# A change to a kernel

A Trainium2 kernel in Tile for eight cores. Each change is traced through the code before it is run; then its result is given, and at the end why.

## The inputs

From the reference program:

~~~python
kernel_name = 'mk_flamingo_gated_d1_seqx_r4_434a43'
~~~

The reference program's inputs, by name, type and shape, before any split over the cores:

~~~text
x: bfloat16 [2, 1024, 256]
ctx_1024: bfloat16 [2, 64, 256]
mask_1x1xSxS2_fk1: bfloat16 [1, 1, 1024, 64]
g_xattn: bfloat16 [1]
g_ffn: bfloat16 [1]
L0_xattn_Wq: bfloat16 [256, 256]
L0_xattn_bq: bfloat16 [256]
L0_xattn_Wk: bfloat16 [256, 256]
L0_xattn_bk: bfloat16 [256]
L0_xattn_Wv: bfloat16 [256, 256]
L0_xattn_bv: bfloat16 [256]
L0_xattn_Wo: bfloat16 [256, 256]
L0_xattn_bo: bfloat16 [256]
L0_ffn_W_fc: bfloat16 [1024, 256]
L0_ffn_b_fc: bfloat16 [1024]
L0_ffn_A_fc: bfloat16 [16, 256]
L0_ffn_B_fc: bfloat16 [1024, 16]
L0_ffn_W_proj: bfloat16 [256, 1024]
L0_ffn_b_proj: bfloat16 [256]
L0_ffn_A_proj: bfloat16 [16, 1024]
L0_ffn_B_proj: bfloat16 [256, 16]
~~~

## The kernel

This version passes the check below.

~~~python
import numpy as np
import ml_dtypes
import concourse.bass as bass
import concourse.tile as tile
from concourse import mybir
from concourse.libnrt import get_dma_mask_from_physical
from concourse.replica_groups import logical_to_physical_core_id, CoreAddress
BF = mybir.dt.bfloat16
F16 = mybir.dt.float16
F32 = mybir.dt.float32
ACTF = mybir.ActivationFunctionType
ALU = mybir.AluOpType
AX = mybir.AxisListType
ET = mybir.EngineType
MAGIC = 1536.0
NEG4 = -4.0e9
SEQ = ("core_b", "hbm")
def input_shard_spec():
    return {
        "x": ("core_a", SEQ, None),
        "ctx_1024": ("core_a", None, None),
        "mask_1x1xSxS2_fk1": (None, None, SEQ, None),
    }
def _consts():
    p = np.arange(128)
    ident = np.eye(128, dtype=np.float32)
    gmask = p[:, None] // 16 == np.arange(8)[None, :]
    hmask = (p[:, None] % 64) // 16 == np.arange(4)[None, :]
    return np.concatenate([ident, gmask, hmask], 1).astype(ml_dtypes.bfloat16)
def kernel(tc: tile.TileContext, ins: dict, outs: list) -> None:
    nc = tc.nc
    ins = {k: v[tuple(slice(None) for _ in v.shape)] for k, v in ins.items()}
    out = outs[0][:, :, :].flatten_outer_dims()
    cnp = _consts()
    cdram = nc.inline_tensor(cnp, name="kconst")
    with (
        tc.sbuf_pool(name="sb", bufs=1) as sb,
        tc.psum_pool(name="psa", bufs=6) as psa,
        tc.psum_pool(name="psb", bufs=2) as psb,
    ):
        _n = [0]
        def S(shape, dt, name):
            return sb.tile(shape, dt, name=name)
        def bank(pool, tag, shape, dt):
            _n[0] += 1
            full = pool.tile([128, 512 if dt == F32 else 1024], dt, name=f"{tag}{_n[0]}", tag=tag)
            n = int(np.prod(shape[1:]))
            ap = full[0 : shape[0], 0:n]
            if len(shape) == 3:
                ap = ap.rearrange("p (a b) -> p a b", a=shape[1])
            return ap
        def PA(shape=(128, 512), dt=F32):
            return bank(psa, "pa", shape, dt)
        def PP(shape=(128, 512), dt=F32):
            return bank(psb, "pp", shape, dt)
        def mm(out_, lhsT, rhs, start=False, stop=False):
            nc.tensor.matmul(out_, lhsT, rhs, start=start, stop=stop)
        const = S([128, cnp.shape[1]], BF, "const")
        x_sb = S([128, 2, 256], BF, "x_sb")
        ctx = S([128, 256], BF, "ctx")
        mask = S([128, 2, 64], BF, "mask")
        wq = S([128, 2, 256], BF, "wq")
        wk = S([128, 2, 256], BF, "wk")
        wv = S([128, 2, 256], BF, "wv")
        wo = S([128, 2, 256], BF, "wo")
        wf = S([128, 8, 256], BF, "wf")
        wp = S([128, 2, 1024], BF, "wp")
        wsh = S([128, 2, 256], BF, "wsh")
        every = S([2, 8], BF, "every")
        bq = S([128, 128], BF, "bq")
        bk = S([128, 128], BF, "bk")
        bv = S([128, 256], BF, "bv")
        bo = S([128, 256], BF, "bo")
        bf = S([128, 128], BF, "bf")
        bp = S([128, 256], BF, "bp")
        af = S([128, 256], BF, "af")
        bfc = S([128, 8, 16], BF, "bfc")
        ap_ = S([128, 1024], BF, "ap")
        bpj = S([128, 2, 16], BF, "bpj")
        gates = S([128, 2], BF, "gates")
        ones = S([128, 128], BF, "ones")
        warm = S([128, 512], BF, "warm")
        eps = S([128, 1], F32, "eps")
        vb = S([128, 8, 34], BF, "vb")
        bpm = S([128, 2, 128], BF, "bpm")
        qm = S([128, 4, 256], BF, "qm")
        km = S([128, 4, 4, 64], BF, "km")
        ctxT = S([128, 2, 2, 64], BF, "ctxT")
        id16 = S([128, 128], F16, "id16")
        tg = S([128, 2], F32, "tg")
        ident = const[:, 0:128]
        gmask = const[:, 128:136]
        hmask = const[:, 136:140]
        w2 = lambda n: ins[n].rearrange("(h p) o -> p h o", p=128)
        row = lambda n: ins[n].rearrange("(a o) -> a o", a=1)
        hp = lambda n: ins[n].rearrange("(h p) -> h p", p=128)
        nc.scalar.preload_act_table_set("natural_log_exp_and_others")
        nc.vector.memset(warm[:], 0.0)
        nc.vector.memset(bk[:], 0.0)
        nc.vector.memset(bq[:], 0.0)
        nc.vector.memset(ctx[64:128, :], 0.0)
        nc.vector.memset(bv[:], 0.0)
        nc.vector.memset(eps[:], 1e-5)
        nc.vector.memset(ones[:], 1.0)
        nc.vector.memset(vb[:], 0.0)
        nc.vector.memset(vb[0:64, :, 32:33], 1.0)
        nc.vector.memset(vb[64:128, :, 33:34], 1.0)
        nc.vector.memset(bo[:], 0.0)
        nc.vector.memset(ap_[:], 0.0)
        nc.vector.memset(bpm[:], 0.0)
        nc.vector.memset(bf[:], 0.0)
        nc.vector.memset(bp[:], 0.0)
        nc.sync.dma_start(x_sb[:], ins["x"][0].rearrange("(t p) d -> p t d", p=128))
        nc.scalar.dma_start(const[:], cdram[:, :])
        nc.sync.dma_start(ctx[0:64, :], ins["ctx_1024"][0])
        pid = nc.sync.partition_id()
        nc.scalar.dma_start(wk[:], w2("L0_xattn_Wk"))
        nc.scalar.dma_start(wq[:], w2("L0_xattn_Wq"))
        m0 = ins["mask_1x1xSxS2_fk1"][0, 0].rearrange("(t p) k -> p t k", p=128)
        nc.scalar.dma_start(mask[:], m0)
        nc.sync.dma_start(wsh[:, 0, :], ins["L0_ffn_W_fc"][bass.ds(pid * 128, 128), :])
        nc.sync.dma_start(
            wsh[:, 1, :], ins["L0_ffn_W_proj"][bass.ds(pid * 32, 32), :].rearrange("r (a c) -> r a c", a=4)
        )
        nc.sync.dma_start(wv[:], w2("L0_xattn_Wv"))
        nc.sync.dma_start(wf[:], ins["L0_ffn_W_fc"].rearrange("(b p) i -> p b i", p=128))
        nc.sync.dma_start(bo[0:1, :], row("L0_xattn_bo"))
        nc.sync.dma_start(wo[:], w2("L0_xattn_Wo"))
        nc.sync.dma_start(wp[:], ins["L0_ffn_W_proj"].rearrange("(b p) f -> p b f", p=128))
        nc.sync.dma_start(ap_[0:32, :], ins["L0_ffn_A_proj"].unsqueeze(0).to_broadcast([2, 16, 1024]))
        nc.sync.dma_start(bp[0:1, :], row("L0_ffn_b_proj"))
        nc.sync.dma_start(bf[0:8, :], ins["L0_ffn_b_fc"].rearrange("(b p) -> b p", p=128))
        res = {}
        fsc = {}
        def layernorm(src, t, tag):
            st = S([128, 6], F32, f"st{tag}{t}")
            mv = S([128, 2], F32, f"mv{tag}{t}")
            rs = S([128, 1], F32, f"rs{tag}{t}")
            xn = S([128, 256], BF, f"xn{tag}{t}")
            nc.vector.bn_stats(st[:], src)
            yield
            nc.vector.bn_aggr(mv[:], st[:])
            nc.scalar.activation(rs[:], mv[:, 1:2], ACTF.Ln, bias=eps[:])
            yield
            res["ln", t] = nc.scalar.activation(rs[:], rs[:], ACTF.Exp, scale=-0.5)
            yield
            nc.vector.tensor_scalar(xn[:], src, mv[:, 0:1], rs[:], op0=ALU.subtract, op1=ALU.mult)
            pt = PA((128, 2, 128), BF)
            for h in range(2):
                nc.tensor.transpose(pt[:, h, :], xn[:, h * 128 : (h + 1) * 128], ident)
            yield
            xT = S([128, 2, 128], BF, f"xT{tag}{t}")
            if tag == "a":
                nc.scalar.copy(xT[:], pt)
            else:
                nc.vector.tensor_scalar(xT[:], pt, fsc["f"][0], None, op0=ALU.mult)
            res[tag, t] = xT
            yield
        def keys():
            pc = PA((128, 2, 128), BF)
            for h in range(2):
                nc.tensor.transpose(pc[:, h, :], ctx[:, h * 128 : (h + 1) * 128], ident)
            yield
            nc.vector.tensor_copy(ctxT[:], pc[:, :, 0:64].unsqueeze(2).to_broadcast([128, 2, 2, 64]))
            yield
            pk3 = PA((128, 2, 64))
            mm(pk3, bk[:], ident[:, 0:2].unsqueeze(2).to_broadcast([128, 2, 64]), start=True)
            for h in range(2):
                for c in range(2):
                    mm(pk3[:, h], wk[:, c, h * 128 : (h + 1) * 128], ctxT[:, c, 0, :], stop=(h == 1 and c == 1))
            yield
            for q in range(2):
                b = 64 * q
                nc.vector.tensor_tensor(
                    km[b : b + 64, q::2],
                    pk3[b : b + 64].unsqueeze(2).to_broadcast([64, 2, 4, 64]),
                    hmask[b : b + 64].unsqueeze(1).unsqueeze(3).to_broadcast([64, 2, 4, 64]),
                    op=ALU.mult,
                )
                yield
        def neg_block(base, gs):
            nc.vector.tensor_scalar(
                km[base : base + 64, gs::2],
                ident[base : base + 64, base : base + 64].unsqueeze(1).unsqueeze(1).to_broadcast([64, 2, 4, 64]),
                NEG4, None, op0=ALU.mult,
            )
        def maskrows():
            pm = PA((128, 2, 128), BF)
            for t in range(2):
                for b in (0, 64):
                    nc.tensor.transpose(pm[b : b + 64, t, :], mask[:, t], ident)
            yield
            for t in range(2):
                for base, gs in ((64, 0), (0, 1)):
                    nc.scalar.copy(
                        qm[base : base + 64, gs::2, t * 128 : (t + 1) * 128],
                        pm[base : base + 64, t].unsqueeze(1).to_broadcast([64, 2, 128]),
                    )
                yield
        def values():
            pv = PA((128, 256))
            mm(pv, ones[:], bv[:], start=True)
            for c in range(2):
                mm(pv, ctxT[:, c].rearrange("p a k -> p (a k)"), wv[:, c, :], stop=(c == 1))
            yield
            for q in range(2):
                b = 64 * q
                nc.scalar.copy(
                    vb[b : b + 64, :, 16 * q : 16 * q + 16],
                    pv[b : b + 64].rearrange("p (j q d) -> p j q d", q=2, d=16)[:, :, q, :],
                )
            yield
        def tanh_gates():
            nc.scalar.activation(tg[:], gates[:], ACTF.Exp, scale=2.0)
            yield
            nc.vector.tensor_scalar(tg[:], tg[:], 1.0, None, op0=ALU.add)
            yield
            nc.vector.reciprocal(tg[:], tg[:])
            yield
            nc.vector.tensor_scalar(tg[:], tg[:], -2.0, 1.0, op0=ALU.mult, op1=ALU.add)
            yield
        def attention(t):
            tok = slice(t * 128, (t + 1) * 128)
            yield from layernorm(x_sb[:, t, :], t, "a")
            xT = res["a", t]
            pq3 = PA((128, 2, 128))
            mm(pq3, bq[:], ident[:, 0:2].unsqueeze(2).to_broadcast([128, 2, 128]), start=True)
            for h in range(2):
                for c in range(2):
                    mm(pq3[:, h], wq[:, c, h * 128 : (h + 1) * 128], xT[:, c, :], stop=(h == 1 and c == 1))
            yield
            nc.scalar.copy(qm[64:128, 1::2, tok], pq3[64:128])
            nc.vector.tensor_copy(qm[0:64, 0::2, tok], pq3[0:64])
            yield
            nm = S([128, 16], BF, f"nm{t}")
            pT = S([128, 8, 128], BF, f"pT{t}")
            pst = {}
            for c in range(2):
                ps = PA()
                for g2 in range(2):
                    g = 2 * c + g2
                    mm(
                        ps[:, g2 * 256 : (g2 + 1) * 256], qm[:, g, tok], km[:, g].rearrange("p a k -> p (a k)"),
                        start=(g2 == 0), stop=(g2 == 1),
                    )
                nc.vector.tensor_reduce(
                    nm[:, c * 8 : (c + 1) * 8], ps.rearrange("p (h k) -> p h k", k=64),
                    axis=AX.X, op=ALU.max, negate=True,
                )
                pst[c] = PA()
                for j in range(4):
                    mm(
                        pst[c][:, j * 128 : (j + 1) * 128],
                        km[:, 2 * c + j // 2, 2 * (j % 2) : 2 * (j % 2) + 2].rearrange("p a k -> p (a k)"),
                        qm[:, 2 * c + j // 2, tok], start=(j == 0),
                    )
                yield
            po = PA((128, 8, 34))
            for c in range(2):
                for j in range(4):
                    for q in range(2):
                        h0 = c * 8 + 2 * j + q
                        mm(
                            pst[c][64 * q : 64 * q + 64, j * 128 : (j + 1) * 128],
                            nm[:, h0 : h0 + 1].to_broadcast([128, 64]), ident, stop=(j == 3),
                        )
                nc.scalar.activation(
                    pT[:, c * 4 : (c + 1) * 4, :], pst[c].rearrange("p (j q) -> p j q", j=4), ACTF.Exp, scale=0.25
                )
                yield
            for j in range(8):
                mm(po[:, j], pT[:, j, :], vb[:, j, :], start=(j == 0), stop=(j == 7))
            rc = S([128, 8, 2], F32, f"rc{t}")
            nc.vector.reciprocal(rc[:], po[:, :, 32:34])
            yield
            at = S([128, 256], BF, f"at{t}")
            nc.vector.tensor_tensor(
                at[:].rearrange("p (j q d) -> p j q d", q=2, d=16),
                po[:, :, 0:32].rearrange("p j (q d) -> p j q d", q=2),
                rc[:].unsqueeze(3).to_broadcast([128, 8, 2, 16]), op=ALU.mult,
            )
            yield
            pw = PA((128, 256))
            mm(pw, ones[:], bo[:], start=True)
            pt = PA((128, 2, 128), BF)
            for h in range(2):
                nc.tensor.transpose(pt[:, h, :], at[:, h * 128 : (h + 1) * 128], ident)
            aT = S([128, 2, 128], BF, f"aT{t}")
            nc.scalar.copy(aT[:], pt)
            yield
            for h in range(2):
                mm(pw, aT[:, h, :], wo[:, h, :], stop=(h == 1))
            x1t = S([128, 256], F32, f"x1{t}")
            res["x1", t] = x1t
            nc.vector.scalar_tensor_tensor(x1t[:], pw, tg[:, 0:1], x_sb[:, t, :], op0=ALU.mult, op1=ALU.add)
            yield
            yield from layernorm(x1t[:], t, "b")
        def absmax():
            am = S([128, 2], BF, "am")
            nc.vector.tensor_reduce(am[:], wsh[:], axis=AX.X, op=ALU.max, apply_absolute_value=True)
            yield
            p1 = PP((2, 128), BF)
            nc.tensor.transpose(p1, am[:], ident)
            yield
            m1 = S([2, 1], BF, "m1")
            nc.vector.tensor_reduce(m1[:], p1, axis=AX.X, op=ALU.max)
            with tc.collective(replica_groups=[list(range(8))], shared_outs=[every[:]], sems=1) as cc:
                (sem,) = cc.sems
                ev = every[:].unsqueeze(2)
                cc.remote_dma_broadcast_einops(ev, m1[:], remote_sem=sem, repeat="R p f -> S p R f")
                cc.wait_inc(sem, 16, acquire=[every[:]])
            yield
        def scales():
            dg = S([2, 2, 8], BF, "dg")
            nc.vector.tensor_tensor(
                dg[:], every[:].unsqueeze(1).to_broadcast([2, 2, 8]),
                ident[0:2, 0:2].unsqueeze(2).to_broadcast([2, 2, 8]), op=ALU.mult,
            )
            p2 = PP((128, 2, 8))
            mm(p2, ones[0:2, :], dg[:], start=True, stop=True)
            yield
            wmax = S([128, 2], F32, "wmax")
            sc = S([128, 2], F32, "sc")
            inv = S([128, 2], F32, "inv")
            inv2 = S([128, 2], F32, "inv2")
            nc.vector.tensor_reduce(wmax[:], p2, axis=AX.X, op=ALU.max)
            yield
            nc.vector.tensor_scalar(sc[:], wmax[:], 1.0 / 127.0, None, op0=ALU.mult)
            yield
            nc.vector.reciprocal(inv[:], sc[:])
            yield
            nc.vector.tensor_scalar(inv2[:], inv[:], 2.0, None, op0=ALU.mult)
            for k, tag in enumerate("fp"):
                fsc[tag] = tuple(v[:, k : k + 1] for v in (sc, inv, inv2))
            yield
        def evacuate(eng, dst, src):
            if eng:
                nc.scalar.activation(dst, src, ACTF.Copy, bias=-MAGIC)
            else:
                nc.vector.tensor_scalar(dst, src, -MAGIC, None, op0=ALU.add)
        wfT = S([128, 2, 1024], BF, "wfT")
        wpT = S([128, 8, 256], BF, "wpT")
        btm = S([128, 8, 128], BF, "btm")
        pbt = S([128, 128], BF, "pbt")
        pbp = S([32, 128], BF, "pbp")
        gmf = S([32, 2], F32, "gmf")
        afs = S([128, 256], BF, "afs")
        q16 = S([128, 8, 256], F16, "q16")
        p16 = S([128, 2, 1024], F16, "p16")
        tgp = S([128, 1], F32, "tgp")
        bps = S([128, 256], BF, "bps")
        def lora():
            p = PP((128, 128), BF)
            nc.tensor.transpose(p, bfc[:].rearrange("p b r -> p (b r)"), ident)
            yield
            nc.scalar.copy(pbt[:], p)
            nc.gpsimd.tensor_tensor(
                btm[:], pbt[:].unsqueeze(1).to_broadcast([128, 8, 128]),
                gmask.unsqueeze(2).to_broadcast([128, 8, 128]), op=ALU.mult,
            )
            yield
            p = PP((32, 128), BF)
            nc.tensor.transpose(p, bpj[:].rearrange("p b r -> p (b r)"), ident)
            yield
            nc.scalar.copy(pbp[:], p)
            nc.gpsimd.tensor_copy(gmf[:], gmask[0:32, 0:2])
            yield
        def scaled_small():
            psc, pinv, pinv2 = fsc["p"]
            nc.gpsimd.tensor_scalar(afs[:], af[:], fsc["f"][2], 0.0, op0=ALU.mult, op1=ALU.add)
            for u in range(2):
                d = p16[:, :, 512 * u : 512 * u + 512]
                nc.gpsimd.tensor_scalar(d, wp[:, :, 512 * u : 512 * u + 512], pinv, MAGIC, op0=ALU.mult, op1=ALU.add)
            for ob in range(2):
                nc.gpsimd.tensor_scalar(
                    bpm[0:32, ob, :], pbp[:], pinv2[0:32], gmf[:, ob : ob + 1], op0=ALU.mult, op1=ALU.mult
                )
            nc.gpsimd.tensor_scalar(bps[:], bp[:], pinv, 0.0, op0=ALU.mult, op1=ALU.add)
            yield
            nc.vector.tensor_tensor(tgp[:], psc, tg[:, 1:2], op=ALU.mult)
            yield
        def prep_f():
            sc, inv, inv2 = fsc["f"]
            for u in range(2):
                d = q16[:, 4 * u : 4 * u + 4]
                nc.vector.tensor_scalar(d, wf[:, 4 * u : 4 * u + 4], inv, MAGIC, op0=ALU.mult, op1=ALU.add)
                yield
                nc.vector.tensor_scalar(d, d, MAGIC + 127, MAGIC - 128, op0=ALU.min, op1=ALU.max)
                yield
            for u in range(2):
                for ih in range(2):
                    pw = PP()
                    mm(
                        pw, afs[:, ih * 128 : (ih + 1) * 128],
                        btm[:, 4 * u : 4 * u + 4].rearrange("p b q -> p (b q)"), start=True,
                    )
                    for b in range(4):
                        mm(
                            pw[:, b * 128 : (b + 1) * 128], q16[:, 4 * u + b, ih * 128 : (ih + 1) * 128], id16[:],
                            stop=(b == 3),
                        )
                    yield
                    evacuate(u == 0 or ih == 0, wfT[:, ih, u * 512 : (u + 1) * 512], pw)
                    yield
        def prep_p():
            for u in range(2):
                d = p16[:, :, 512 * u : 512 * u + 512]
                nc.vector.tensor_scalar(d, d, MAGIC + 127, MAGIC - 128, op0=ALU.min, op1=ALU.max)
                yield
            for u in range(4):
                pw = PP()
                for b in range(2):
                    fb = 2 * u + b
                    for ob in range(2):
                        mm(
                            pw[:, b * 256 + ob * 128 : b * 256 + (ob + 1) * 128],
                            p16[:, ob, fb * 128 : (fb + 1) * 128], id16[:], start=(b == 0 and ob == 0),
                        )
                for b in range(2):
                    fb = 2 * u + b
                    mm(
                        pw[:, b * 256 : (b + 1) * 256], ap_[:, fb * 128 : (fb + 1) * 128],
                        bpm[:].rearrange("p b q -> p (b q)"), stop=(b == 1),
                    )
                yield
                evacuate(u % 2, wpT[:, 2 * u : 2 * u + 2, :].rearrange("p b o -> p (b o)"), pw)
                yield
        ot = {}
        def ffn(t):
            gT = S([128, 8, 128], BF, f"gT{t}")
            for c in range(2):
                ph = PA()
                mm(
                    ph.rearrange("p (b q) -> p b q", b=4), bf[:],
                    ident[:, 4 * c : 4 * c + 4].unsqueeze(2).to_broadcast([128, 4, 128]), start=True,
                )
                for b in range(4):
                    fb = 4 * c + b
                    for ih in range(2):
                        mm(
                            ph[:, b * 128 : (b + 1) * 128], wfT[:, ih, fb * 128 : (fb + 1) * 128],
                            res["b", t][:, ih, :], stop=(b == 3 and ih == 1),
                        )
                nc.scalar.activation(
                    gT[:, c * 4 : (c + 1) * 4, :], ph.rearrange("p (b q) -> p b q", b=4), ACTF.Gelu
                )
                yield
            py = PA((128, 256))
            mm(py, ones[:], bps[:], start=True)
            for fb in range(8):
                mm(py, gT[:, fb, :], wpT[:, fb, :], stop=(fb == 7))
            o = S([128, 256], BF, f"o{t}")
            nc.vector.scalar_tensor_tensor(o[:], py, tgp[:], res["x1", t][:], op0=ALU.mult, op1=ALU.add)
            ot[t] = o
            yield
        pwarm = PA()
        def heat(n):
            for _ in range(n):
                mm(pwarm, warm[:, 0:128], warm[:], start=True, stop=True)
        class Steps:
            def __init__(self, gen):
                self.gen, self.done = gen, 0
            def __call__(self, upto):
                while self.done < upto:
                    next(self.gen)
                    self.done += 1
        with tc.manual_schedule(engines={ET.PE, ET.Activation, ET.DVE, ET.Pool}):
            for t, n in ((bk, "k"), (bq, "q")):
                nc.gpsimd.dma_start(t[0:2, :], hp(f"L0_xattn_b{n}"))
            nc.gpsimd.dma_start(bfc[:], ins["L0_ffn_B_fc"].rearrange("(b p) r -> p b r", p=128))
            nc.gpsimd.dma_start(bv[0:1, :], row("L0_xattn_bv"))
            nc.gpsimd.dma_start(bpj[:], ins["L0_ffn_B_proj"].rearrange("(b p) r -> p b r", p=128))
            nc.gpsimd.dma_start(gates[:, 0:1], row("g_xattn").to_broadcast([128, 1]))
            nc.gpsimd.dma_start(gates[:, 1:2], row("g_ffn").to_broadcast([128, 1]))
            nc.gpsimd.dma_start(af[:], ins["L0_ffn_A_fc"].unsqueeze(0).to_broadcast([8, 16, 256]))
            a0, a1 = Steps(attention(0)), Steps(attention(1))
            ky, mk, vl, gt = Steps(keys()), Steps(maskrows()), Steps(values()), Steps(tanh_gates())
            lo, ab, sl = Steps(lora()), Steps(absmax()), Steps(scales())
            ss, wfp, wpp = Steps(scaled_small()), Steps(prep_f()), Steps(prep_p())
            f0, f1 = Steps(ffn(0)), Steps(ffn(1))
            heat(6)
            a0(1), a1(1)
            ky(1)
            a0(2), a1(2)
            a0(3), a1(3)
            neg_block(64, 0)
            ky(2)
            heat(1)
            ky(3)
            a0(4), a1(4)
            neg_block(0, 1)
            ky(4)
            a0(5)
            mk(1)
            a0(6)
            a1(5)
            mk(2)
            a0(7)
            ky(5)
            a1(6)
            lo(1)
            mk(3)
            a1(7)
            lo(2)
            ab(1)
            a0(8)
            a0(9)
            ab(2)
            a1(8)
            ab(3)
            vl(2)
            a0(10)
            nc.vector.tensor_copy(id16[:], ident)
            gt(1)
            a1(9)
            a0(11)
            lo(4)
            gt(4)
            sl(1)
            a1(10)
            a0(12)
            a1(11)
            sl(2)
            a0(13)
            sl(5)
            ss(2)
            wfp(1)
            a0(14)
            a1(12)
            wfp(2)
            a1(13)
            wfp(3)
            a0(15)
            wfp(5)
            a1(14)
            wfp(6)
            a0(16)
            wfp(7)
            a1(15)
            a0(17)
            wfp(8)
            a0(18), a1(16)
            wpp(1)
            wfp(9)
            a1(17)
            wfp(10)
            a1(18)
            a0(19)
            wfp(11)
            a1(19)
            a0(20)
            wpp(3)
            a1(20)
            wfp(12)
            wpp(4)
            wpp(5)
            f0(1)
            wpp(7)
            f0(2)
            wpp(9)
            f1(1)
            wpp(10)
            f1(2)
            f0(3)
            f1(3)
        recv = [S([128, 7, 256], BF, f"recv{t}") for t in range(2)]
        orow = out.rearrange("(r t p) d -> t p r d", t=2, p=128)
        with tc.collective(
            replica_groups=[list(range(8))], shared_outs=[recv[0][:], recv[1][:]], sems=2
        ) as cc:
            for arm in tc.SwitchCoreId([ET.Pool, ET.SP], n=128):
                r = arm.logical % 8
                base = arm.logical - r
                phys = [logical_to_physical_core_id(base + k, arm.node_id_4) for k in range(8)]
                if r:
                    dst = CoreAddress.from_physical(phys[0])
                    for t in range(2):
                        cc.remote_dma(
                            recv[t][:, r - 1, :], ot[t][:], remote_sem=cc.sems[t], pid=dst.pnc,
                            routing_id=dst.rid, dma_engine_mask=get_dma_mask_from_physical(phys[r], phys[0]),
                        )
                else:
                    cc.wait_entry_barrier(synchronizes=[recv[0][:], recv[1][:]])
                    inc = sum(get_dma_mask_from_physical(p, phys[0]).bit_count() for p in phys[1:])
                    for t in range(2):
                        cc.wait_inc(cc.sems[t], inc, acquire=[recv[t][:]])
                        nc.sync.dma_start(orow[t, :, 0, :], ot[t][:])
                        nc.sync.dma_start(orow[t, :, 1:8, :], recv[t][:])
~~~

## The check

Each version is built for the chip and then run in the instruction-level simulator with its race detector on. The run must end, and the outputs must be finite and agree with the reference within bounds. A version can fail by a data race, a semaphore race, a deadlock, NaN or inf, wrong values, a read of memory that it has not written, or a refusal by the build. The simulator fills memory that was never written with NaN and refuses most reads of bytes that still belong to an earlier tile. Tile gives a tile its slot at its first write; tiles of one tag take their slots in the order in which the code first writes them, while other ready work may be reordered; a deadlock over slots is found when the kernel is built.

## Change 1, to the kernel above

~~~diff
--- before.py
+++ after.py
@@ -83,8 +83,8 @@
         eps = S([128, 1], F32, "eps")
         vb = S([128, 8, 34], BF, "vb")
         bpm = S([128, 2, 128], BF, "bpm")
-        qm = S([128, 4, 256], BF, "qm")
-        km = S([128, 4, 4, 64], BF, "km")
+        qm = [S([128, 2, 256], BF, f"qm{q}") for q in range(2)]
+        km = [S([128, 2, 4, 64], BF, f"km{q}") for q in range(2)]
         ctxT = S([128, 2, 2, 64], BF, "ctxT")
         id16 = S([128, 128], F16, "id16")
         tg = S([128, 2], F32, "tg")
@@ -172,15 +172,15 @@
             for q in range(2):
                 b = 64 * q
                 nc.vector.tensor_tensor(
-                    km[b : b + 64, q::2],
+                    km[q][b : b + 64],
                     pk3[b : b + 64].unsqueeze(2).to_broadcast([64, 2, 4, 64]),
                     hmask[b : b + 64].unsqueeze(1).unsqueeze(3).to_broadcast([64, 2, 4, 64]),
                     op=ALU.mult,
                 )
                 yield
-        def neg_block(base, gs):
+        def neg_block(base, q):
             nc.vector.tensor_scalar(
-                km[base : base + 64, gs::2],
+                km[q][base : base + 64],
                 ident[base : base + 64, base : base + 64].unsqueeze(1).unsqueeze(1).to_broadcast([64, 2, 4, 64]),
                 NEG4, None, op0=ALU.mult,
             )
@@ -191,14 +191,14 @@
                     nc.tensor.transpose(pm[b : b + 64, t, :], mask[:, t], ident)
             yield
             for t in range(2):
-                for base, gs in ((64, 0), (0, 1)):
+                for base, q in ((64, 0), (0, 1)):
                     nc.scalar.copy(
-                        qm[base : base + 64, gs::2, t * 128 : (t + 1) * 128],
+                        qm[q][base : base + 64, :, t * 128 : (t + 1) * 128],
                         pm[base : base + 64, t].unsqueeze(1).to_broadcast([64, 2, 128]),
                     )
                 yield
         def values():
-            pv = PA((128, 256))
+            pv = PP((128, 256))
             mm(pv, ones[:], bv[:], start=True)
             for c in range(2):
                 mm(pv, ctxT[:, c].rearrange("p a k -> p (a k)"), wv[:, c, :], stop=(c == 1))
@@ -229,19 +229,18 @@
                 for c in range(2):
                     mm(pq3[:, h], wq[:, c, h * 128 : (h + 1) * 128], xT[:, c, :], stop=(h == 1 and c == 1))
             yield
-            nc.scalar.copy(qm[64:128, 1::2, tok], pq3[64:128])
-            nc.vector.tensor_copy(qm[0:64, 0::2, tok], pq3[0:64])
+            nc.scalar.copy(qm[1][64:128, :, tok], pq3[64:128])
+            (nc.vector.tensor_copy if t == 0 else nc.scalar.copy)(qm[0][0:64, :, tok], pq3[0:64])
             yield
             nm = S([128, 16], BF, f"nm{t}")
             pT = S([128, 8, 128], BF, f"pT{t}")
             pst = {}
             for c in range(2):
                 ps = PA()
-                for g2 in range(2):
-                    g = 2 * c + g2
+                for q in range(2):
                     mm(
-                        ps[:, g2 * 256 : (g2 + 1) * 256], qm[:, g, tok], km[:, g].rearrange("p a k -> p (a k)"),
-                        start=(g2 == 0), stop=(g2 == 1),
+                        ps[:, q * 256 : (q + 1) * 256], qm[q][:, c, tok], km[q][:, c].rearrange("p a k -> p (a k)"),
+                        start=(q == 0), stop=(q == 1),
                     )
                 nc.vector.tensor_reduce(
                     nm[:, c * 8 : (c + 1) * 8], ps.rearrange("p (h k) -> p h k", k=64),
@@ -251,8 +250,8 @@
                 for j in range(4):
                     mm(
                         pst[c][:, j * 128 : (j + 1) * 128],
-                        km[:, 2 * c + j // 2, 2 * (j % 2) : 2 * (j % 2) + 2].rearrange("p a k -> p (a k)"),
-                        qm[:, 2 * c + j // 2, tok], start=(j == 0),
+                        km[j // 2][:, c, 2 * (j % 2) : 2 * (j % 2) + 2].rearrange("p a k -> p (a k)"),
+                        qm[j // 2][:, c, tok], start=(j == 0),
                     )
                 yield
             po = PA((128, 8, 34))
@@ -334,7 +333,7 @@
                 fsc[tag] = tuple(v[:, k : k + 1] for v in (sc, inv, inv2))
             yield
         def evacuate(eng, dst, src):
-            if eng:
+            if eng == "A":
                 nc.scalar.activation(dst, src, ACTF.Copy, bias=-MAGIC)
             else:
                 nc.vector.tensor_scalar(dst, src, -MAGIC, None, op0=ALU.add)
@@ -400,7 +399,7 @@
                             stop=(b == 3),
                         )
                     yield
-                    evacuate(u == 0 or ih == 0, wfT[:, ih, u * 512 : (u + 1) * 512], pw)
+                    evacuate("ADAA"[2 * u + ih], wfT[:, ih, u * 512 : (u + 1) * 512], pw)
                     yield
         def prep_p():
             for u in range(2):
@@ -423,7 +422,7 @@
                         bpm[:].rearrange("p b q -> p (b q)"), stop=(b == 1),
                     )
                 yield
-                evacuate(u % 2, wpT[:, 2 * u : 2 * u + 2, :].rearrange("p b o -> p (b o)"), pw)
+                evacuate("DADA"[u], wpT[:, 2 * u : 2 * u + 2, :].rearrange("p b o -> p (b o)"), pw)
                 yield
         ot = {}
         def ffn(t):
@@ -489,46 +488,49 @@
             ky(3)
             a0(4), a1(4)
             neg_block(0, 1)
-            ky(4)
+            ky(5)
             a0(5)
+            a1(5)
+            lo(2)
             mk(1)
             a0(6)
-            a1(5)
             mk(2)
             a0(7)
-            ky(5)
             a1(6)
-            lo(1)
             mk(3)
             a1(7)
-            lo(2)
             ab(1)
             a0(8)
+            ab(2)
             a0(9)
-            ab(2)
+            ab(3)
+            lo(3)
             a1(8)
-            ab(3)
+            gt(1)
             vl(2)
             a0(10)
-            nc.vector.tensor_copy(id16[:], ident)
-            gt(1)
+            gt(2)
             a1(9)
             a0(11)
-            lo(4)
-            gt(4)
             sl(1)
             a1(10)
+            gt(3)
+            sl(2)
             a0(12)
             a1(11)
-            sl(2)
+            sl(3)
+            gt(4)
+            sl(4)
             a0(13)
             sl(5)
             ss(2)
+            nc.vector.tensor_copy(id16[:], ident)
             wfp(1)
             a0(14)
             a1(12)
             wfp(2)
             a1(13)
+            lo(4)
             wfp(3)
             a0(15)
             wfp(5)
@@ -539,26 +541,29 @@
             a1(15)
             a0(17)
             wfp(8)
+            wfp(9)
             a0(18), a1(16)
-            wpp(1)
-            wfp(9)
             a1(17)
             wfp(10)
             a1(18)
             a0(19)
+            wpp(1)
+            a1(19)
             wfp(11)
-            a1(19)
             a0(20)
             wpp(3)
+            wfp(12)
             a1(20)
-            wfp(12)
+            wpp(2)
+            wpp(5)
             wpp(4)
-            wpp(5)
             f0(1)
+            wpp(6)
+            f0(2)
             wpp(7)
-            f0(2)
             wpp(9)
             f1(1)
+            wpp(8)
             wpp(10)
             f1(2)
             f0(3)
~~~

### Trace

1. The hunks, in diff order.
   - `qm` and `km` become lists of two tiles, `[128,2,256]` and `[128,2,4,64]` bf16. The bytes in total are unchanged.
   - `keys` and `neg_block` write `km[q][base:base+64]` instead of a stepped slice.
   - `maskrows` writes `qm[q]`. `values` takes its bank from `PP` (tag pp, 2 slots) instead of `PA` (tag pa, 6 slots).
   - `attention` copies `pq3` into `qm[1]` and `qm[0]`, with ScalarE for both when t is 1. The score matmuls index `qm[q][:, c]` and `km[q][:, c]`.
   - `evacuate` compares with "A". The strings are "ADAA" for `wfT` and "DADA" for `wpT`.
   - The step list is reordered: `ky(5)`, `lo`, `ab`, `gt`, `sl`, the `id16` copy, `wfp` and `wpp`.

2. Does the split keep the group numbering? Before, group g = 2c+g2 was reached with `q::2`, so q=0 held g=0,2 and q=1 held g=1,3. Now tile q, index c holds g=2c+q. In the transposed scores, j=0,1 gives `2*c + 0` and j=2,3 gives `2*c + 1`, now `km[j // 2][:, c]`. For c=1, j=3 the old g was 3 and the new one is tile 1, index 1. The numbering is the same.

3. Is every byte of the four tiles written before its first read at `a0(8)`?
   - `km[0]`: partitions 0-63 by `keys` q=0 (step 4), 64-127 by `neg_block(64, 0)`.
   - `km[1]`: 64-127 by `keys` q=1 (step 5), 0-63 by `neg_block(0, 1)`. `ky(5)` now stands directly after `neg_block(0, 1)`.
   - `qm[0]`: 0-63 from `pq3`, 64-127 by `maskrows` with (64,0). `qm[1]`: the reverse.
   - Token half 0 of the mask rows comes at `mk(2)`, and `a0(8)` follows. Half 1 comes at `mk(3)`, before `a1(8)`.
   All of these precede the reads.

4. Are the new operands legal? `nc.scalar.copy` reads PSUM `pq3[0:64]` and writes SBUF, and the Trainium skill's PSUM page allows ScalarE any such read. "ADAA" has index 2u+ih from 0 to 3; "DADA" has u from 0 to 3. Both engines apply the same -MAGIC. Nothing is out of range.

5. Can tag pp, with two slots, block? First writes in order, with the step of the last reader:
   - lora bank 1: step 1, freed at step 2, both inside `lo(2)`.
   - `p1`: `ab(2)`, freed at `ab(3)`.
   - lora bank 2: `lo(3)`, not read until `lo(4)`.
   - `pv`: `vl(2)`, written and freed there, beside lora bank 2, so two are live.
   - `p2`: `sl(1)`, freed at `sl(2)`, again two live.
   - prep_f bank 1: `wfp(5)`, after `lo(4)`.
   - Then prep_f banks 2 and 3 come at steps 7 and 9; bank 2 is evacuated at step 8.
   - Late part: `wfp(11)`, `wpp(3)`, `wfp(12)`, then `wpp(5)` runs steps 4 and 5. At `wfp(11)` and `wpp(3)` two are live; both are evacuated before the third.
   `wpp(2)`, `wpp(4)` and `wpp(8)` do nothing, since `done` has passed them. There is no cycle here.

6. Can tag pa, with six slots, block? At `a0(9)` two `pst` banks of t=0 are live. `a1(8)` adds one `ps` and one `pst`, making four. `a0(10)` frees one, and `a1(9)` adds two more at its peak. The count stays at or below six. Early on, `pwarm`, `pc` and `pk3`, then the two `pt` of step 4, also stay below six.

7. What do the moved lora steps write? A `Steps` call runs the generator to its next yield.
   - Step 1: `nc.tensor.transpose(p, bfc[:]...)`.
   - Step 2: `pbt` and `btm`.
   - Step 3: the second transpose into a pp bank.
   - Step 4: `nc.scalar.copy(pbp[:], p)` and `nc.gpsimd.tensor_copy(gmf[:], gmask[0:32, 0:2])`.
   So `pbp` and `gmf` have their only writes in step 4.

8. Where does step 4 stand now? The removed line `lo(4)` stood after `a0(11)`, before `sl(1)`. The new list has `lo(3)` after `ab(3)`, and `lo(4)` after `a1(13)`, just before `wfp(3)`.

9. Who reads `pbp` and `gmf`, and when? `scaled_small` step 1 holds `nc.gpsimd.tensor_scalar(bpm[0:32, ob, :], pbp[:], pinv2[0:32], gmf[:, ob : ob + 1], ...)`, for ob=0 and ob=1. `ss(2)` stands after `sl(5)`, before the `id16` copy, `wfp(1)`, `a0(14)`, `a1(12)`, `wfp(2)`, `a1(13)`. At `ss(2)` lora has `done` = 3. Does an earlier line fill either tile? The memsets cover `bpm`, `bp`, `bf` and others, but not `pbp` or `gmf`, and no DMA targets them.

10. Could ordering by the framework rescue the read? Dependencies follow the order in which the accesses are traced. At the read no write of `pbp` or `gmf` has been traced, so there is no earlier write to wait for; the later write in `lo(4)` would be ordered behind the read. Within the `manual_schedule` block Pool is one of the listed engines, so the Pool copy to `gmf` also stands behind the Pool read. On every schedule the first trip, ob=0, reads 32 partitions of both tiles that nothing has filled.

11. Are the other moved reads sound? `tgp` in `ss(2)` needs `tg`, and `gt(4)` precedes it. `id16` is copied before `wfp(5)`, its first reader. `btm` comes from `lo(2)`, and `vb` from `vl(2)`, before `a0(12)`. `dg` at `sl(1)` needs `every`, which comes at `ab(3)`. `f0(1)` and `f0(2)` need `wfT`, and `wfp(12)`, which completes it, precedes both. These close.

12. Weighing: the split, the pp bank of `values` and the slot counts hold. The move of `lo(4)` behind `ss(2)` makes `bpm` be computed from `pbp` and `gmf` before either is written. This is certain, and is met at the Pool `tensor_scalar` for ob=0, before any output. NaN further on would be a consequence of the same read. The forecast is a read of memory never written.

Verdict before the run: it reads memory that it has not written, or goes out of bounds (chance of passing: 3 in 100).

### Result

The version read memory that it had not written, or went out of bounds.

~~~text
concourse.bass_interp.WorkerFailure: Worker process crashed during simulation: 1 (exit code 1), 2 (exit code 1), 3 (exit code 1), 4 (exit code 1), 5 (exit code 1), 6 (exit code 1), 7 (exit code 1), 8 (exit code 1)
Worker 1 raised RuntimeError: Attempt to read data for sbuf tensor pbp_176 (id: 45) accessed memory that's uninitialized
(The other workers' errors are in this exception's `raised`, and on stderr.)
~~~

## Trying a fix

Steps 8 to 10 found this: the message's `pbp_176` is the tile `pbp`, which the first Pool read in `ss(2)` meets while `lo(4)` is still to come. A repair has to trace `lo(4)` before `ss(2)`; that fills `gmf` as well.

~~~diff
--- before.py
+++ after.py
@@ -524,4 +524,5 @@
             a0(13)
             sl(5)
+            lo(4)
             ss(2)
             nc.vector.tensor_copy(id16[:], ident)
@@ -531,5 +532,4 @@
             wfp(2)
             a1(13)
-            lo(4)
             wfp(3)
             a0(15)
~~~

With `lo(4)` between `sl(5)` and `ss(2)`, `pbp` and `gmf` are written before `bpm` is computed from them. The order of first writes under tag pp is unchanged, and the second lora bank is now released earlier: `p2` at `sl(1)` still sees two live banks and `wfp(5)` sees none. ScalarE and Pool gain no wait on later work. What remains is a fault elsewhere in the reordered list that the crash hid; the other first reads all have earlier writers. Chance of passing: 92 in 100.

The patched version passed the check.

The run confirms that the reordered version passes once `lo(4)` stands before `ss(2)`; the patched version was not run on a chip. The patch cures the fault and gives up only the late place of `lo(4)`. The split tiles and the other moves stay, though no run tested them alone. The try's phrase "the first Pool read in `ss(2)`" is false: the `afs` instruction and the two `p16` instructions read first, and `pbp` is met by the `bpm` instruction for ob=0.

## Why change 1 failed

The rule that decides the case is that a read in straight code does not wait for a write traced after it; it rests on the framework's tracking of traced accesses, and the call order supplies the rest. Before the change, `lo(4)` stood ahead of `sl(1)` and `ss(2)`.

A chip would be harmed too (not run): `bpm` would be built from leftover SBUF bytes and then feeds `wpT` through the matmul with `ap_`, whose rows 0 to 31 hold weights.

The trace in hindsight. The forecast was right. Steps 8 to 10 decided it, and they hold.

Step 5's late part holds: `wpp(3)`, `wpp(5)` and `wpp(9)` precede `wpp(2)`, `wpp(4)` and `wpp(8)`. Step 7 is false in one sentence: a `Steps` call does not run the generator to its next yield but up to the step number it is given, so `lo(2)` runs two steps where it follows `a1(5)`, and `wpp(2)` runs none. Its list of what each step writes is right, and the forecast does not turn on that sentence.

Step 6's peak was estimated rather than listed bank by bank; a deadlock over slots is found when the kernel is built, and the reordered version got past the build into the simulation, which settles the slot doubts of steps 5 and 6.

To carry over. When a staged generator's call is moved in a hand-written schedule, list the tiles its moved steps write and check that every reader that needs those writes, here `ss(2)` reading `pbp` and `gmf`, still comes after them in trace order.
